# Hand-over from the row sweep to the column sweep, and the PSUM banks used for expert sums in the last region

A Trainium2 kernel in raw Bass, reviewed for correctness before it was run.

## The reference

~~~python
import numpy as np
import jax
import jax.numpy as jnp
def _softmax(x, axis=-1):
    return jax.nn.softmax(x, axis=axis)
def _gelu(x):
    return jax.nn.gelu(x, approximate=True)
def _silu(x):
    return jax.nn.silu(x)
def _sigmoid(x):
    return jax.nn.sigmoid(x)
def _layernorm(x, axis=-1, eps=1e-05):
    m = jnp.mean(x, axis=axis, keepdims=True)
    v = jnp.var(x, axis=axis, keepdims=True)
    return (x - m) / jnp.sqrt(v + eps)
def _scatter_add(tgt, idx, src, axis=0):
    return tgt.at[idx].add(src)
def _segment_sum(src, seg, n):
    return jax.ops.segment_sum(src, seg, n)
kernel_name = 'mk_metaformer_d1_conv_nchw128_r2_fd9990'
def setup_inputs(seed: int=0):
    np.random.seed(seed)
    _w = jnp.asarray
    def _rec_inputs():
        import jax
        import jax.numpy as jnp
        _gk = jax.random.key(seed)
        x = -0.0001142 + 0.9999 * jax.random.normal(jax.random.fold_in(_gk, 1), (16, 64, 36, 100), jnp.float32)
        return x
    x = _rec_inputs()
    def _L0_conv_setup():
        import jax, jax.numpy as jnp
        import numpy as np
        B, C, H, W = (16, 64, 36, 100)
        K, PAD = (9, 4)
        def conv1d(x, w):
            return jax.lax.conv_general_dilated(x, w, window_strides=(1,), padding=[(PAD, PAD)], dimension_numbers=('NCH', 'OIH', 'NCH'))
        def sweep_fwd(seq, w):
            def step(carry, row):
                new = row + jax.nn.relu(conv1d(carry, w))
                return (new, new)
            _, out = jax.lax.scan(step, seq[0], seq[1:])
            return jnp.concatenate([seq[:1], out], axis=0)
        def sweep_bwd(seq, w):
            rev = seq[::-1]
            def step(carry, row):
                new = row + jax.nn.relu(conv1d(carry, w))
                return (new, new)
            _, out = jax.lax.scan(step, rev[0], rev[1:-1])
            return jnp.concatenate([seq[:1], out[::-1], seq[-1:]], axis=0)
        key = jax.random.key(seed)
        kx, kd, ku, kr, kl = jax.random.split(key, 5)
        s = 0.03
        return {'x': jax.random.normal(kx, (B, C, H, W), jnp.float32), 'w_d': jax.random.normal(kd, (C, C, 1, K), jnp.float32) * s, 'w_u': jax.random.normal(ku, (C, C, 1, K), jnp.float32) * s, 'w_r': jax.random.normal(kr, (C, C, K, 1), jnp.float32) * s, 'w_l': jax.random.normal(kl, (C, C, K, 1), jnp.float32) * s}
    _L0_conv_all = _L0_conv_setup()
    _L0_conv_in = {k: v for k, v in _L0_conv_all.items() if k in ('w_d', 'w_u', 'w_r', 'w_l')}
    del _L0_conv_all
    def _L0_ffn_setup():
        import jax, jax.numpy as jnp
        import numpy as np
        B, N, D, C, E, K = (8, 4096, 64, 64, 8, 2)
        key = jax.random.key(seed)
        k0, k1, k2 = jax.random.split(key, 3)
        x = jax.random.normal(k0, (B, N, D), dtype=jnp.float32)
        router_w = jax.random.normal(k1, (D, E), dtype=jnp.float32) * 0.05
        router_b = jnp.zeros((E,), dtype=jnp.float32)
        expert_w = jax.random.normal(k2, (E, D, C), dtype=jnp.float32) * (1.0 / np.sqrt(D))
        expert_b = jnp.zeros((E, C), dtype=jnp.float32)
        return {'x': x, 'router_w': router_w, 'router_b': router_b, 'expert_w': expert_w, 'expert_b': expert_b}
    _L0_ffn_all = _L0_ffn_setup()
    _L0_ffn_in = {k: v for k, v in _L0_ffn_all.items() if k in ('router_w', 'router_b', 'expert_w', 'expert_b')}
    del _L0_ffn_all
    return {'x': x, 'L0_conv_w_d': _L0_conv_in['w_d'], 'L0_conv_w_u': _L0_conv_in['w_u'], 'L0_conv_w_r': _L0_conv_in['w_r'], 'L0_conv_w_l': _L0_conv_in['w_l'], 'L0_ffn_router_w': _L0_ffn_in['router_w'], 'L0_ffn_router_b': _L0_ffn_in['router_b'], 'L0_ffn_expert_w': _L0_ffn_in['expert_w'], 'L0_ffn_expert_b': _L0_ffn_in['expert_b']}
def reference(x, L0_conv_w_d, L0_conv_w_u, L0_conv_w_r, L0_conv_w_l, L0_ffn_router_w, L0_ffn_router_b, L0_ffn_expert_w, L0_ffn_expert_b):
    import jax
    import jax.numpy as jnp
    def _L0_conv_ref(x, w_d, w_u, w_r, w_l):
        import jax, jax.numpy as jnp
        import numpy as np
        B, C, H, W = (16, 64, 36, 100)
        K, PAD = (9, 4)
        def conv1d(x, w):
            return jax.lax.conv_general_dilated(x, w, window_strides=(1,), padding=[(PAD, PAD)], dimension_numbers=('NCH', 'OIH', 'NCH'))
        def sweep_fwd(seq, w):
            def step(carry, row):
                new = row + jax.nn.relu(conv1d(carry, w))
                return (new, new)
            _, out = jax.lax.scan(step, seq[0], seq[1:])
            return jnp.concatenate([seq[:1], out], axis=0)
        def sweep_bwd(seq, w):
            rev = seq[::-1]
            def step(carry, row):
                new = row + jax.nn.relu(conv1d(carry, w))
                return (new, new)
            _, out = jax.lax.scan(step, rev[0], rev[1:-1])
            return jnp.concatenate([seq[:1], out[::-1], seq[-1:]], axis=0)
        wd = w_d[:, :, 0, :]
        wu = w_u[:, :, 0, :]
        wr = w_r[:, :, :, 0]
        wl = w_l[:, :, :, 0]
        rows = jnp.transpose(x, (2, 0, 1, 3))
        rows = sweep_fwd(rows, wd)
        rows = sweep_bwd(rows, wu)
        x = jnp.transpose(rows, (1, 2, 0, 3))
        cols = jnp.transpose(x, (3, 0, 1, 2))
        cols = sweep_fwd(cols, wr)
        cols = sweep_bwd(cols, wl)
        return jnp.transpose(cols, (1, 2, 3, 0))
    def _L0_ffn_ref(x, router_w, router_b, expert_w, expert_b):
        import jax, jax.numpy as jnp
        import numpy as np
        B, N, D, C, E, K = (8, 4096, 64, 64, 8, 2)
        router_probs = jax.nn.softmax(x @ router_w + router_b, axis=-1)
        top_p, top_i = jax.lax.top_k(router_probs, K)
        top_p = top_p / jnp.sum(top_p, axis=-1, keepdims=True)
        expert_out = jnp.einsum('bnd,edc->bnec', x, expert_w) + expert_b
        gathered = jnp.take_along_axis(expert_out, top_i[..., None], axis=2)
        return jnp.einsum('bnk,bnkc->bnc', top_p, gathered)
    def _gn(v, G=32, eps=1e-05):
        B_, C_, H_, W_ = v.shape
        g = v.reshape(B_, G, C_ // G, H_, W_)
        m = jnp.mean(g, axis=(2, 3, 4), keepdims=True)
        s = jnp.var(g, axis=(2, 3, 4), keepdims=True)
        return ((g - m) / jnp.sqrt(s + eps)).reshape(v.shape)
    def _ln_c(v, eps=1e-06):
        m = jnp.mean(v, axis=1, keepdims=True)
        s = jnp.var(v, axis=1, keepdims=True)
        return (v - m) / jnp.sqrt(s + eps)
    def _ln_t(v, eps=1e-05):
        m = jnp.mean(v, axis=-1, keepdims=True)
        s = jnp.var(v, axis=-1, keepdims=True)
        return (v - m) / jnp.sqrt(s + eps)
    def _to_tokens(v):
        B_, C_, H_, W_ = v.shape
        return v.reshape(B_, C_, H_ * W_).transpose(0, 2, 1)
    def _from_tokens(t, like):
        B_, C_, H_, W_ = like.shape
        return t.transpose(0, 2, 1).reshape(B_, C_, H_, W_)
    x = x + _L0_conv_ref(_ln_c(x), L0_conv_w_d, L0_conv_w_u, L0_conv_w_r, L0_conv_w_l)
    t = _to_tokens(x)
    t = t + _L0_ffn_ref(_ln_t(t), L0_ffn_router_w, L0_ffn_router_b, L0_ffn_expert_w, L0_ffn_expert_b)
    x = _from_tokens(t, x)
    return x
_drawn_inputs = setup_inputs
def setup_inputs(seed=0):
    import zlib
    import numpy as np
    out = dict(_drawn_inputs(seed))
    spreads = {'L0_ffn_router_b': (0.0, 0.1), 'L0_ffn_expert_b': (0.0, 0.368)}
    factors = {}
    for name, (base, spread) in spreads.items():
        noise = np.random.default_rng([zlib.crc32(name.encode()), seed]).standard_normal(out[name].shape)
        drawn = base * np.exp(spread * noise) if base else spread * noise
        out[name] = jnp.asarray(drawn.astype(out[name].dtype))
    for name, factor in factors.items():
        out[name] = (out[name] * factor).astype(out[name].dtype)
    return out
~~~

## The kernel before

This version passed the check below.

Parts that the change does not touch are left out, as marked.

~~~python
from contextlib import ExitStack
import concourse.bass as bass
from concourse import mybir
F32 = mybir.dt.float32
F32R = mybir.dt.float32r
ALU = mybir.AluOpType
ACT = mybir.ActivationFunctionType
AX = mybir.AxisListType
def metaformer_kernel(nc, x, x_tok, x_col, w_d, w_u, w_r, w_l, router_w, router_b, expert_w, expert_b, out):
    HP, P, G, W, BG = out.shape
    B, C, H = G * BG, P // 2, 2 * HP
    E = expert_w.shape[0]
    WP = W // 2
    SH = w_d.shape[1]
    SHIFTS = [0, -1, 1, -2, 2]
    REG = B * W
    NV, NH = BG * WP, HP * BG
    CH = 4
    NC = REG // CH
    TN = 128
    TILES = -(-REG // TN)
    TAIL = REG - (TILES - 1) * TN
    NG = TILES * 2
    TC = 3
    NCK = -(-TILES // TC)
    TOKS = TILES * TN
    CLW = P + 2 * E
    BIG = 1.0e30
    ctx = ExitStack()
    with ctx:
        def sb(name, shape, dt=F32):
            return ctx.enter_context(nc.sbuf_tensor(name, shape, dt))
        def sem(name):
            return ctx.enter_context(nc.semaphore(name))
# ... lines 35 to 38 left out
        COLS = 5
        NBLK = W // COLS
# ... lines 41 to 47 left out
        NSM = NG * E
# ... lines 49 to 62 left out
        PT = [(0, 7), (7, TILES)]
# ... lines 64 to 88 left out
        twin = [ctx.enter_context(nc.psum_tensor(f"twin{i}", [P, 2, 512], F32)) for i in range(4)]
        banks = [twin[i // 2][:, i % 2] for i in range(8)]
        CONV = [0, 1]
        CEN0, VAR0 = [2, 3, 6, 7], [4, 5]
        FRONT = 2 * CH
        FLIP = [2, 1]
        SUMS, LOG, CTB = [4, 5], 6, 7
        PREP = [6, 7]
        EARLY_CT, EARLY_TB = [2, 3, 7], [4, 5]
        ACT_TILES = [(4, 6), (4, 6)]
        COPY_TILES = [(0, 1, 2, 5, 10, 11, 12), (0, 1, 2, 5, 10, 11)]
        LAST_ACT, LAST_COPY, LAST_WHOLE = (1, 4, 7, 9), (), (3, 6, 11)
        TERMS = [(0, 0), (0, 1), (1, 0)]
        LAG = 3
        QUAD = 4
        BC = 3
        BLOCK = 2 * REG // TN
# ... lines 106 to 108 left out
        REGIONS = [EARLY0, EARLY1[:-1], LATE0 + EARLY1[-1:], LATE1]
        for b in range(2, HP // 2):
            REGIONS += [list(range(b * BLOCK, b * BLOCK + BLOCK // 2 + 1)), list(range(b * BLOCK + BLOCK // 2 + 1, (b + 1) * BLOCK))]
        NR = len(REGIONS)
        FIRST_W = min(t * TN % (REG // G) // BG for r in REGIONS[0:2] for t in r)
        NT = [len(r) for r in REGIONS]
        NCH = [-(-t // TC) for t in NT]
        NBK = [-(-t // BC) for t in NT]
# ... lines 117 to 125 left out
        NGR = [len(groups(r)) for r in range(NR)]
        def tile_no(r):
            return sum(NT[:r])
        def chunk_no(r):
            return sum(NCH[:r])
        def back_no(r):
            return sum(NBK[:r])
        def group_no(r):
            return sum(NGR[:r])
        def act_tiles(r):
            return LAST_ACT if r == NR - 1 else ACT_TILES[r % 2]
        def copy_tiles(r):
            return LAST_COPY if r == NR - 1 else COPY_TILES[r % 2]
        def whole_tiles(r):
            return LAST_WHOLE if r == NR - 1 else ()
        def gated_with_act(r):
            return act_tiles(r) + copy_tiles(r)
        def pool_tiles(r, p):
            return tile_no(r) + sum(k not in whole_tiles(r) for k in range(p + 1))
        def act_gates(r, p):
            return sum(len(gated_with_act(k)) for k in range(r)) + sum(a <= p for a in gated_with_act(r))
        def stored_after(j):
            last = max((r, k) for r in range(NR) for k, (lo, hi) in enumerate(groups(r))
                       if any(j * REG < (t + 1) * TN and t * TN < (j + 1) * REG for t in REGIONS[r][lo:hi]))
            return group_no(last[0]) + last[1] + 1
        bias_row = banks[LOG][:, 2 * NSM + 3 * NG:2 * NSM + 3 * NG + E]
        def stage_of(n):
            k = n % (2 * BLOCK)
            return k % 6 if k < 30 else (k - 30) % 5
        def stage(r, p):
            return gated[stage_of(tile_no(r) + p)]
        def stage_age(r, p):
# ... lines 158 to 170 left out
        NCST = 4 + E + 3 + 1
        SMN = 17
        GAP_STEP = 8
        EX_STEP = 12
        TURN_AT = [[(7, 1), (8, 1), (9, 1), (10, 2), (12, 1)],
                   [(7, 1), (8, 1), (9, 1), (10, 2)]]
        COPY_AT = [[(7, 1), (8, 0), (9, 1), (11, 0), (11, 1)],
                   [(7, 0), (8, 0), (10, 0), (11, 0)]]
        VAR_AT = [[(8, 1), (8, 2), (9, 2), (11, 2), (12, 2)],
                   [(8, 0), (8, 2), (9, 2), (11, 0)]]
        INV_AT = [[(9, 1), (9, 1), (10, 0), (12, 1), (12, 1)],
                   [(8, 0), (8, 1), (11, 1), (11, 1)]]
        SCALE_AT = [[(9, 0), (9, 1), (10, 1), (12, 1), (12, 1)],
                   [(9, 0), (11, 0), (11, 1), (11, 1)]]
        BACK_AT = [[(0, 2), (2, 2), (3, 2), (5, 1)],
                   [(1, 2), (3, 0), (3, 2), (5, 1), (6, 1)]]
        HIGH_AT = [[(1, 0), (2, 0), (4, 0), (5, 0)],
                   [(1, 0), (3, 0), (3, 0), (5, 0), (5, 1)]]
        LOW_AT = [[(1, 1), (3, 0), (3, 2), (5, 2)],
                   [(2, 0), (3, 0), (4, 0), (5, 1), (6, 1)]]
        STEP_AT = [[(2, 2), (3, 1), (4, 0), (4, 2), (5, 1), (6, 0), (7, 0), (8, 0), (8, 1), (9, 1), (10, 0), (11, 0), (11, 0), (11, 1), (11, 2), (12, 1), (12, 2)],
                   [(2, 1), (2, 2), (3, 0), (3, 2), (4, 0), (4, 2), (5, 2), (6, 1), (6, 2), (8, 0), (9, 0), (9, 1), (9, 2), (10, 2), (11, 0), (11, 2), (11, 2)]]
        S0 = 2 * W - 2 - 28
        FRONTS = [(0, c) for c in range(NCH[0])] + [(1, c) for c in range(NCH[1])]
        TURN_STEP = [0, 1, 2, 3, 4, 9, 10, 11, 12]
        BACK_STEP = [4, 5, 6, 7, 8]
        VAR_STEP = [1, 2, 3, 4, 5, 10, 11, 12, 13]
        SCALE_STEP = [2, 3, 4, 5, 6, 11, 12, 13, 14]
        LOW_STEP = [5, 6, 7, 8, 9]
        GATE_STEP = [(8, 0), (9, 0), (10, 1), (11, 1), (12, 1), (13, 1), (14, 0), (14, 1), (15, 0), (15, 1), (16, 0), (16, 1),
                     (17, 0), (17, 1), (18, 0), (18, 1), (19, 0)]
        EXP_AT = [(11, 0), (7, 1)]
# ... lines 203 to 208 left out
        XPART = [(0, 1), (1, 2), (2, 4), (4, 6), (6, 8)]
# ... lines 210 to 226 left out
        s_ln3 = sem("s_ln3")
        s_rs = sem("s_rs")
        s_sc = sem("s_sc")
        s_tt = sem("s_tt")
        s_ev = sem("s_ev")
        s_ln = sem("s_ln")
        s_r = sem("s_r")
        s_xn = sem("s_xn")
        s_h = [sem(f"s_h{g}") for g in range(G)]
        s_l = [sem(f"s_l{g}") for g in range(G)]
        s_mm = [sem(f"s_mm{g}") for g in range(G)]
        s_new = [sem(f"s_new{g}") for g in range(G)]
        s_trv = sem("s_trv")
        s_tra = sem("s_tra")
        s_k = [sem(f"s_k{g}") for g in range(G)]
        s_hm = [sem(f"s_hm{g}") for g in range(G)]
        s_xc = [sem("s_xc0"), sem("s_xc1")]
        s_cb = [sem(f"s_cb{g}") for g in range(G)]
        s_ct = sem("s_ct")
        s_sq2 = sem("s_sq2")
        s_cp = sem("s_cp")
        s_vr = sem("s_vr")
        s_ln2 = sem("s_ln2")
        s_r2 = sem("s_r2")
        s_xn2 = sem("s_xn2")
# ... lines 252 to 265 left out
        def _(sp):
# ... lines 267 to 278 left out
            for q in range(2):
                half = slice(q * C, (q + 1) * C)
                sp.dma_start(ew[half, 0:E * C].rearrange("p (e c) -> p e c", e=E),
                              expert_w.rearrange("e d c -> d e c")).then_inc(s_eraw, 16)
                sp.dma_start(ew[half, E * C:], router_w).then_inc(s_eraw, 16)
            sp.dma_start(eb[:, 0:E * C],
                          expert_b.rearrange("(o e) c -> o (e c)", o=1).broadcast_to([P, E * C])).then_inc(s_eraw, 16)
# ... lines 286 to 301 left out
            for j in sorted(range(HP - 1), key=stored_after):
                sp.wait_ge(s_o, 2 + stored_after(j))
                for g in range(G):
                    sp.dma_start(out[j, :, g], cols[:, j, g]).then_inc(s_out, 16)
            flat = out[HP - 1].rearrange("p g w b -> p (g w b)")
            begin = 0
            for g, (lo, hi) in enumerate(groups(NR - 1)):
                end = (REGIONS[NR - 1][hi - 1] + 1) * TN - (HP - 1) * REG
                sp.wait_ge(s_o, 2 + group_no(NR - 1) + g + 1)
                sp.dma_start(flat[:, begin:end], act_buf[:, (HP - 1) * REG + begin:(HP - 1) * REG + end]).then_inc(s_out, 16)
                begin = end
            sp.wait_ge(s_out, (HP - 1) * 32 + len(groups(NR - 1)) * 16)
        @block.gpsimd
        def _(pool):
            nc.gpsimd.memset(ident[:, :], 0.0).then_inc(s_id0, 1)
            pool.wait_ge(s_id0, 1)
            nc.gpsimd.affine_select(out=ident[:, :], in_=ident[:, :], compare_op=ALU.not_equal, fill=1.0,
# ... lines 319 to 321 left out
            def centre(n, slot, part):
                k = 2 * (PT[part][1] - PT[part][0])
                xs = by_group(by_token[slot][part])
                pool.wait_ge(s_mn, n + 1)
                nc.gpsimd.tensor_tensor(xs, xs, tmean[part].unsqueeze(2).to_broadcast([P, k, C]), ALU.add).then_inc(s_ce, 1)
            def scale(n, slot, part):
                k = 2 * (PT[part][1] - PT[part][0])
# ... lines 329 to 337 left out
            def copy_back(u, i, slot, w):
                for g in range(G):
                    pool.wait_ge(s_k[g], u + 1)
                    nc.gpsimd.tensor_tensor(cols[:, :, g, w], kbuf[:, g], x_blk[:, slot, i, g], ALU.add).then_inc(s_cb[g], 1)
            def columns(k, slot, visit, count=COLS):
                pool.wait_ge(s_xc[slot], 16 * visit)
                for i in range(count):
                    copy_back(k * COLS + (W - 1 + i), i, slot, k * -COLS + (W - 1 - i))
            def scale_tokens(r, c, half=None):
                n, b, k = chunk_no(r) + c, (chunk_no(r) + c) % 2, len(tiles_of(c, r))
                inv = stat[:, 2, b, 0:2 * k].rearrange("p (t q) -> p t q", q=2).unsqueeze(3)
# ... lines 349 to 359 left out
            UNROLLED = (S0 - W + 1) // (2 * COLS) * 2
# ... lines 361 to 365 left out
            for k in range(UNROLLED, NBLK):
                pool.wait_ge(s_xc[k % 2], 16 * (k // 2 + 1))
                for i in range(COLS):
                    u, w = k * COLS + W - 1 + i, W - 1 - k * COLS - i
                    for g in range(G):
# ... lines 371 to 373 left out
                        else:
                            t = cols[:, :, g, 0]
                            nc.gpsimd.tensor_tensor(t, t, x_blk[:, 1, COLS - 1, g], ALU.add).then_inc(s_cb[g], 1)
                        for m, step in enumerate(SCALE_STEP):
                            if step == u - S0:
                                scale_tokens(*FRONTS[m], half=g)
            def pair_sums(r, p):
# ... lines 381 to 386 left out
                if p in copy_tiles(r):
# ... lines 388 to 390 left out
                    return
                nc.gpsimd.tensor_tensor(buf[:, 0:4], buf[:, 0:4], buf[:, 4:8], ALU.add).then_inc(s_ps, 1)
            def region(r, now, front):
                for p in range(NT[r]):
# ... lines 395 to 403 left out
        def _(act):
            act.dma_start(raw_w[:, 0], w_d).then_inc(s_wd, 16)
            nc.scalar.preload_act_table_set("natural_log_exp_and_others")
            def token_means(n, part):
                act.wait_ge(s_ms, n + 1)
                if later(n - 1):
                    act.wait_ge(s_ce, n - 1)
                act.activation(tmean[part], tsum[part], ACT.Copy, scale=-1.0 / C).then_inc(s_mn, 1)
            def token_squares(n, slot, part):
                act.wait_ge(s_ce, n + 1)
# ... lines 414 to 423 left out
            def evict(n, j, part):
                lo, hi = PT[part][0] * P, min(PT[part][1] * P, REG)
                act.wait_ge(s_tt, n + 1)
                act.activation(act_buf[:, :].rearrange("p (j r) -> p j r", j=HP)[:, j, lo:hi], twin[FLIP[part]][:, :, :].rearrange("p b n -> p (b n)")[:, 0:hi - lo],
                               ACT.Copy).then_inc(s_ev, 1)
            def first_rows(g):
                act.wait_ge(s_xn, 3 + g)
                act.activation(carry[:, 0, g], rows[:, 0, g], ACT.Copy).then_inc(s_h[g], 1)
            act.wait_ge(s_cst, NCST)
            act.wait_ge(s_wd, 16)
            act.activation(vw[:, 0, 0], raw_w[:, 0], ACT.Copy).then_inc(s_wh, 1)
            def square_front(k):
                act.wait_ge(s_d, k + 1)
                act.activation(early[:, 0, k % 4], banks[CEN0[k % 4]][:, 0:NC], ACT.Square).then_inc(s_sq, 1)
            def inv_std_front(k):
                act.wait_ge(s_v, k + 1)
                if k >= 4:
                    act.wait_ge(s_xn, k - 1)
                act.activation(early[:, 1, k % 4], banks[VAR0[k % 2]][:, 0:NC], ACT.Ln, bias=eps_c[:, 0:1]).then_inc(s_ln, 1)
                act.wait_ge(s_ln, k + 1)
                act.activation(early[:, 2, k % 4], early[:, 1, k % 4], ACT.Exp, scale=-0.5).then_inc(s_r, 1)
            def down_round(t, g):
                act.wait_ge(s_new[g], t)
                act.activation(carry[:, 0, g], rows[:, t, g], ACT.Copy).then_inc(s_h[g], 1)
            def down_pair(i, slot, now=True):
                n = 2 * i
# ... lines 450 to 495 left out
            act.wait_ge(s_wu, 16)
            act.activation(vw[:, 1, 0], raw_w[:, 1], ACT.Copy).then_inc(s_wh, 1)
            with act.Fori(1, HP // 2 - 1) as i:
                for slot in range(2):
                    down_pair(2 * i + slot, slot)
            down_pair(HP - 2, 0, now=False)
            for g in range(G):
                down_round(H - 1, g)
            def round_row(t, par, q):
                for g in range(G):
                    act.wait_ge(s_new[g], t)
                    act.activation(carry[:, 0, g], new_row[:, par, q, g], ACT.Copy).then_inc(s_h[g], 1)
            def move_cross(j, par):
                for g in range(G):
                    for q in range(2):
                        dst = cols[q * C:(q + 1) * C, j, g].rearrange("p (w a) b -> p w a b", a=2)[:, :, 1 - q]
                        src = new_row[(1 - q) * C:(2 - q) * C, par, q, g].rearrange("p (w b) -> p w b", b=BG)
                        act.activation(dst, src, ACT.Copy).then_inc(s_tra, 1)
            round_row(H, 1, 0)
            act.wait_ge(s_trv, G)
            move_cross(HP - 1, 1)
            with act.Fori(0, (HP - 2) // 2) as i:
                for par in range(2):
                    t = 4 * i + 2 * par + H + 1
                    round_row(t, par, 1)
                    round_row(t + 1, par, 0)
                    move_cross(HP - 2 - par - 2 * i, par)
            round_row(2 * H - 3, 0, 1)
            for g in range(G):
                act.wait_ge(s_new[g], 2 * H - 2)
            move_cross(0, 0)
            def copy_back(u, w):
                for g in range(G):
                    act.wait_ge(s_k[g], u + 1)
                    act.activation(cols[:, :, g, w], kbuf[:, g], ACT.Copy).then_inc(s_cb[g], 1)
            with act.Fori(1, W - 1) as u:
                copy_back(u, u)
            def copy_tokens(r, c, bank=CTB):
                n, b, k = chunk_no(r) + c, (chunk_no(r) + c) % 2, len(tiles_of(c, r))
                src = banks[bank][:, 0:TC * CLW].rearrange("p (t n) -> p t n", t=TC)[:, 0:k]
                act.wait_ge(s_ct, n + 1)
                if later(n - 1):
                    act.wait_ge(s_vr, n - 1)
                if r > 0:
                    last = min(TC * c + k, NT[r - 1]) - 1
                    act.wait_ge(s_tb, back_no(r - 1) + last // BC + 1)
                act.activation(sqt[:, b, 0:k], src[:, :, 0:P], ACT.Square).then_inc(s_sq2, 1)
                act.activation(tl[c][:, 0:k], src, ACT.Copy).then_inc(s_cp, 1)
            def inv_std_tokens(r, c):
                n, b, k = chunk_no(r) + c, (chunk_no(r) + c) % 2, len(tiles_of(c, r))
# ... lines 546 to 550 left out
                act.activation(stat[:, 2, b, 0:2 * k], stat[:, 1, b, 0:2 * k], ACT.Exp, scale=-0.5).then_inc(s_r2, 1)
            def first_part(r, c, bank=CTB):
                n, k = back_no(r) + c, len(back_of(c, r))
                act.wait_ge(s_tb, n + 1)
# ... lines 555 to 561 left out
            def gate_odd(r, p):
# ... lines 563 to 567 left out
                if p in copy_tiles(r):
                    src = result(r, p)[:, 1, :].rearrange("p (e c) -> p e c", e=E)
                    act.activation(stage(r, p)[:, :, C:P], src, ACT.Copy).then_inc(s_ga, 1)
                    return
                for e in range(E):
                    last = act.activation(stage(r, p)[:, e, C:P], result(r, p)[:, 1, e * C:(e + 1) * C],
                                          ACT.Copy, scale=gate[r % 2][:, 2 * p + 1, e:e + 1])
                last.then_inc(s_ga, 1)
            def region(r, now, front):
                q = r % 2
# ... lines 578 to 609 left out
        def _(dve):
            nc.vector.memset(best[:, :, :], 0.0).then_inc(s_xn, 2)
            nc.vector.memset(void[:, 0:1], 0.0).then_inc(s_o, 2)
            nc.vector.memset(void[:, 1:2], 0.0).then_inc(s_tra, 1)
            for g in range(G):
                nc.vector.memset(void[:, 2 + g:3 + g], 0.0).then_inc(s_cb[g], 1)
            for q in range(2):
                for a in range(2):
                    nc.vector.memset(mean_w[q * C:(q + 1) * C, a * C:(a + 1) * C],
                                     1.0 / C if a == q else 0.0).then_inc(s_cst, 1)
            for e in range(E):
                nc.vector.memset(rank_w[:, :, e], float(E - e)).then_inc(s_cst, 1)
# ... lines 622 to 625 left out
            dve.wait_ge(s_cst, 4)
            nc.vector.tensor_tensor(center_w[:, :], ident[:, :], mean_w[:, :], ALU.subtract).then_inc(s_cst, 1)
            dve.wait_ge(s_cst, NCST)
            def low_weights(k):
                dve.wait_ge(s_wh, k + 1)
                nc.vector.tensor_tensor(vw[:, k, 1], raw_w[:, k], vw[:, k, 0].bitcast(F32), ALU.subtract).then_inc(s_wv, 1)
            def normalise_front(k):
                dve.wait_ge(s_r, k + 1)
                nc.vector.tensor_tensor(rows[:, k // G, k % G], banks[CEN0[k % 4]][:, 0:NC], early[:, 2, k % 4], ALU.mult).then_inc(s_xn, 1)
            def token_sums(n, slot, part, visit):
                dve.wait_ge(s_xt[slot][part], 16 * visit)
                if later(n - 1):
                    dve.wait_ge(s_mn, n - 1)
                nc.vector.tensor_reduce(tsum[part], by_token[slot][part].rearrange("p (k c) -> p k c", c=C), AX.X, ALU.add).then_inc(s_ms, 1)
            def square_sums_front(n, part):
                dve.wait_ge(s_sq3, n + 1)
                if later(n - 1):
                    dve.wait_ge(s_rs, n - 1)
                nc.vector.tensor_reduce(tsq[part], squares[part].rearrange("p (k c) -> p k c", c=C), AX.X, ALU.add).then_inc(s_sv, 1)
            low_weights(0)
            for g in range(G):
# ... lines 647 to 650 left out
            def down_step(t, g, between):
                row = rows[:, t, g]
                dve.wait_ge(s_mm[g], t)
                nc.vector.scalar_tensor_tensor(row, banks[CONV[g]][:, 0:NV], 0.0, row, ALU.max, ALU.add).then_inc(s_new[g], 1)
                between()
                dve.wait_ge(s_h[g], t + 1)
# ... lines 657 to 682 left out
            dve.wait_ge(s_eraw, 6 * 16)
            nc.vector.tensor_tensor(ew[:, 0:E * C], ew[:, 0:E * C], banks[PREP[0]][:, 0:E * C], ALU.subtract).then_inc(s_em, 1)
            nc.vector.tensor_tensor(ew[:, E * C:], ew[:, E * C:], banks[PREP[1]][:, 0:E], ALU.subtract).then_inc(s_em, 1)
            dve.wait_ge(s_em, 2)
            nc.vector.scalar_tensor_tensor(ew[:, 0:E * C], eb[:, 0:E * C], 1.0 / C, ew[:, 0:E * C], ALU.mult, ALU.add).then_inc(s_em, 1)
            nc.vector.memset(cl_w[:, P:], 0.0).then_inc(s_em, 1)
            dve.wait_ge(s_em, 4)
            nc.vector.tensor_copy(em[:, 0], ew[:, 0:E * C]).then_inc(s_em, 1)
            for q in range(2):
                half = slice(q * C, (q + 1) * C)
                nc.vector.tensor_copy(cl_w[half, P + q * E:P + (q + 1) * E], ew[half, E * C:]).then_inc(s_em, 1)
            nc.vector.tensor_copy(bias_row, eb[:, E * C:]).then_inc(s_em, 1)
            dve.wait_ge(s_em, 8)
# ... lines 696 to 699 left out
            down_pair(HP - 2, 0, 0, now=False)
            dve.wait_ge(s_ev, 2 * (HP - 2))
            for g in range(G):
                down_step(H - 1, g, lambda: None)
            def up_step(t, h, par, q):
                for g in range(G):
                    dve.wait_ge(s_mm[g], t)
                    nc.vector.scalar_tensor_tensor(new_row[:, par, q, g], banks[CONV[g]][:, 0:NV], 0.0, rows[:, h, g],
                                                   ALU.max, ALU.add).then_inc(s_new[g], 1)
                    dve.wait_ge(s_h[g], t + 1)
                    nc.vector.tensor_tensor(carry[:, 1, g], new_row[:, par, q, g],
                                            carry[:, 0, g].bitcast(F32), ALU.subtract).then_inc(s_l[g], 1)
            def move_same(j, par):
                for g in range(G):
                    for q in range(2):
                        half = slice(q * C, (q + 1) * C)
                        dst = cols[half, j, g].rearrange("p (w a) b -> p w a b", a=2)[:, :, q]
                        src = new_row[half, par, q, g].rearrange("p (w b) -> p w b", b=BG)
                        nc.vector.tensor_copy(dst, src).then_inc(s_trv, 1)
            PM = 2 * G
            for g in range(G):
                nc.vector.tensor_copy(new_row[:, 1, 1, g], rows[:, H - 1, g]).then_inc(s_trv, 1)
            up_step(H, H - 2, 1, 0)
            dve.wait_ge(s_trv, G)
            move_same(HP - 1, 1)
            with dve.Fori(0, (HP - 2) // 2) as i:
                h_odd = [i * -4 + (H - 3 - 2 * par) for par in range(2)]
                h_even = [i * -4 + (H - 4 - 2 * par) for par in range(2)]
                for par in range(2):
                    t = 4 * i + 2 * par + H + 1
                    if par == 1:
                        dve.wait_ge(s_tra, PM * (2 * i + 1) + 1)
                    else:
                        dve.wait_ge(s_tra, PM * 2 * i + 1)
                    up_step(t, h_odd[par], par, 1)
                    up_step(t + 1, h_even[par], par, 0)
                    move_same(HP - 2 - par - 2 * i, par)
            dve.wait_ge(s_tra, PM * (HP - 2) + 1)
            up_step(2 * H - 3, 1, 0, 1)
            for g in range(G):
                nc.vector.tensor_copy(new_row[:, 0, 0, g], rows[:, 0, g]).then_inc(s_new[g], 1)
            for g in range(G):
                dve.wait_ge(s_new[g], 2 * H - 2)
            move_same(0, 0)
            dve.wait_ge(s_tra, PM * HP + 1)
            dve.wait_ge(s_trv, G + PM * HP)
            for g in range(G):
                nc.vector.tensor_copy(kbuf[:, g], cols[:, :, g, 0]).then_inc(s_k[g], 1)
            def square_sums(r, c):
                n, b, k = chunk_no(r) + c, (chunk_no(r) + c) % 2, len(tiles_of(c, r))
                dve.wait_ge(s_sq2, n + 1)
                if later(n - 1):
                    dve.wait_ge(s_ln2, n - 1)
                nc.vector.tensor_reduce(stat[:, 0, b, 0:2 * k], sqt[:, b, 0:k].rearrange("p t (q c) -> p (t q) c", q=2),
                                        AX.X, ALU.add).then_inc(s_vr, 1)
            def second_part(r, c, bank=CTB):
                n, k = back_no(r) + c, len(back_of(c, r))
                dve.wait_ge(s_th, n + 1)
                span = slice(BC * TN * c, BC * TN * c + TN * k)
                nc.vector.scalar_tensor_tensor(tok[:, r % 2, 1, span], banks[bank][:, 0:TN * k], 1.0, tok[:, r % 2, 0, span].bitcast(F32),
                                               ALU.add, ALU.subtract).then_inc(s_tl, 1)
            def spread(v, k):
                return v.unsqueeze(2).to_broadcast([P, k, E])
# ... lines 763 to 788 left out
            def softmax(r, k):
                if k == 0:
                    dve.wait_ge(s_xn2, chunk_no(r) + NCH[r])
                elif k == EX_STEP:
                    dve.wait_ge(s_ex, r + 1)
                if k > 0:
                    dve.wait_ge(s_sm, r * SMN + k)
                softmax_steps(r)[k]().then_inc(s_sm, 1)
            def col_step(u, w, also=None):
                for g in range(G):
                    dve.wait_ge(s_hm[g], u)
                    dve.wait_ge(s_cb[g], u)
                    nc.vector.scalar_tensor_tensor(kbuf[:, g], banks[CONV[g]][:, 0:NH].rearrange("p (j b) -> p j b", j=HP), 0.0,
                                                   cols[:, :, g, w], ALU.max, ALU.add).then_inc(s_k[g], 1)
                    if also is not None:
                        also(g)
            with dve.Fori(1, W) as u:
                col_step(u, u)
            with dve.Fori(W, S0) as u:
                w = u * -1 + (2 * W - 2)
                col_step(u, w)
            for u in range(S0, 2 * W - 2):
                def also(g):
                    for m, step in enumerate(VAR_STEP):
                        if (step, 0) == (u - S0, g):
                            square_sums(*FRONTS[m])
                    for c, step in enumerate(LOW_STEP):
                        if (step, 1) == (u - S0, g):
                            second_part(0, c, EARLY_TB[c % 2])
# ... lines 818 to 821 left out
            def gate_tile(r, p):
# ... lines 823 to 825 left out
                if later(n - age + 1):
                    dve.wait_ge(s_y, n - age + 1)
                dve.wait_ge(s_p, n + 1)
                qs = 1 if p in gated_with_act(r) else 2
                src = result(r, p)[:, 0:qs].rearrange("p q (e c) -> p q e c", e=E)
                scl = gate[r % 2][:, 2 * p:2 * p + qs].unsqueeze(3).to_broadcast([P, qs, E, C])
                dst = stage(r, p)[:, :, 0:qs * C].rearrange("p e (q c) -> p q e c", q=qs)
                nc.vector.tensor_tensor(dst, src, scl, ALU.mult).then_inc(s_g, 1)
            def add_out(r, g):
                lo, hi = groups(r)[g]
                dve.wait_ge(s_y, tile_no(r) + hi)
                dst = tokens_of(r, lo, hi).rearrange("p (t r n) -> p r t n", r=2, n=C)
                src = twin[SUMS[0] // 2][:, :, 0:(hi - lo) * C].rearrange("p r (t n) -> p r t n", n=C)
                nc.vector.tensor_tensor(dst, src, dst, ALU.add).then_inc(s_o, 1)
            def add_behind(r, p):
                for g, (lo, hi) in enumerate(groups(r)):
                    if hi - 1 + LAG == p:
                        add_out(r, g)
                if r > 0:
                    for g, (lo, hi) in enumerate(groups(r - 1)):
                        if hi - 1 + LAG == NT[r - 1] + p:
                            add_out(r - 1, g)
            def region(r, now, front):
                q = r % 2
                for p in range(NT[r]):
# ... lines 851 to 869 left out
        def _(pe):
            mm = nc.tensor.matmul
            def row_step(t, k, g):
# ... lines 873 to 881 left out
                if not isinstance(t, int) or t > 1:
                    taps(1, 0, False, False)
                    pe.wait_ge(s_l[g], t)
                    taps(0, 1, False, True).then_inc(s_mm[g], 1)
                else:
                    pe.wait_ge(s_wv, 1)
                    taps(1, 0, False, False)
                    pe.wait_ge(s_l[g], t)
                    taps(0, 1, False, True).then_inc(s_mm[g], 1)
            def center_front(k):
                pe.wait_ge(s_x[next(i for i, (lo, hi) in enumerate(XPART) if lo <= k < hi)], 16)
# ... lines 893 to 902 left out
            def turn(n, slot, part):
# ... lines 904 to 907 left out
                for p in range(lo, hi):
                    k = TAIL if p == TILES - 1 else TN
                    o = p - lo
                    last = mm(twin[FLIP[part]][:, o // 4, o % 4 * TN:o % 4 * TN + k], by_token[slot][part][0:k, o * P:(o + 1) * P],
                              ident[0:k, 0:k], start=True, stop=True, is_transpose=True)
                last.then_inc(s_tt, 1)
            def down_pair(i, slot):
                for m in range(CH):
# ... lines 916 to 938 left out
            mm(banks[PREP[0]][:, 0:E * C], mean_w[:, :], ew[:, 0:E * C], start=True, stop=True)
            mm(banks[PREP[1]][:, 0:E], mean_w[:, :], ew[:, E * C:], start=True, stop=True).then_inc(s_cmean, 1)
            with pe.Fori(1, HP // 2 - 1) as i:
                for slot in range(2):
# ... lines 943 to 947 left out
            with pe.Fori(H, 2 * H - 2) as t:
                for g in range(G):
                    row_step(t, 1, g)
            def tokens(r, c, bank=CTB):
                n = chunk_no(r) + c
                if r < 2:
# ... lines 954 to 960 left out
                else:
                    pe.wait_ge(s_tl, back_no(r))
                    if r == 2:
                        for g in range(G):
                            pe.wait_ge(s_cb[g], 2 * W - 1)
                for k, p in enumerate(tiles_of(c, r)):
                    last = mm(banks[bank][:, CLW * k:CLW * (k + 1)], tokens_of(r, p, p + 1), cl_w[:, :],
                              start=True, stop=True)
                last.then_inc(s_ct, 1)
            def channels(r, c, bank=CTB):
                back = back_of(c, r)
                pe.wait_ge(s_xn2, chunk_no(r) + back[-1] // TC + 1)
                if r == 0:
                    if c >= 2:
                        pe.wait_ge(s_tl, c - 1)
                elif c == 0:
                    pe.wait_ge(s_cp, chunk_no(r) + NCH[r])
                else:
                    pe.wait_ge(s_tl, back_no(r) + c)
                for k, p in enumerate(back):
                    last = mm(banks[bank][:, TN * k:TN * (k + 1)], tl[p // TC][:, p % TC, 0:P], ident[:, :],
                              start=True, stop=True, is_transpose=True)
                last.then_inc(s_tb, 1)
            def col_step(u, k):
                for g in range(G):
                    pe.wait_ge(s_k[g], u)
                    for si, s in enumerate(SHIFTS):
                        lo, hi = max(0, -s), min(HP, HP - s)
                        last = mm(banks[CONV[g]][:, lo * BG:hi * BG], hw[:, k, si],
                                  kbuf[:, g, lo + s:hi + s].rearrange("p j b -> p (j b)"),
                                  start=si == 0, stop=si == SH - 1)
                    last.then_inc(s_hm[g], 1)
            pe.wait_ge(s_wcol, 2 * 16)
            with pe.Fori(1, W) as u:
                col_step(u, 0)
            with pe.Fori(W, S0) as u:
                col_step(u, 1)
            pe.wait_ge(s_em, 9)
            for u in range(S0, 2 * W - 2):
                col_step(u, 1)
                for m, step in enumerate(TURN_STEP):
                    if step == u - S0:
                        tokens(*FRONTS[m], EARLY_CT[m % 3])
                for c, step in enumerate(BACK_STEP):
                    if step == u - S0:
                        channels(0, c, EARLY_TB[c % 2])
            def experts(r, p):
                span = slice(TN * p, TN * (p + 1))
                if p % BC == 0:
                    pe.wait_ge(s_tl, back_no(r) + p // BC + 1)
                n = tile_no(r) + p
                if n >= 2:
# ... lines 1013 to 1016 left out
                elif n == 1:
                    for g in range(G):
                        pe.wait_ge(s_k[g], 2 * W - 2)
                for k, (l, b) in enumerate(TERMS):
                    for q in range(2):
                        half = slice(q * C, (q + 1) * C)
                        last = mm(result(r, p)[:, q, 0:E * C], tok[half, r % 2, l, span], em[half, b],
                                  start=k == 0, stop=k == len(TERMS) - 1)
                last.then_inc(s_p, 1)
            def sum_experts(r, p):
                g, lo = next((g, lo) for g, (lo, hi) in enumerate(groups(r)) if lo <= p < hi)
                if p in whole_tiles(r):
                    pe.wait_ge(s_g, tile_no(r) + p + 1)
                else:
                    pe.wait_ge(s_ps, pool_tiles(r, p))
                if p == lo:
                    pe.wait_ge(s_o, group_no(r) + g + 2)
                col, count = (p - lo) * C, E if p in copy_tiles(r) + whole_tiles(r) else E // 2
                for e in range(count):
                    for h in range(2):
                        half = slice(h * C, (h + 1) * C)
                        last = mm(banks[SUMS[h]][:, col:col + C], stage(r, p)[half, e], ident[half, half],
                                  start=e == 0, stop=e == count - 1, is_transpose=True)
                last.then_inc(s_y, 1)
            def region(r, now, front):
                q = r % 2
                for p in range(NT[r]):
                    for place in range(3):
                        if place == 1:
                            experts(r, p)
                        elif place == 2:
                            if p >= LAG:
                                sum_experts(r, p - LAG)
                            elif r > 0:
# ... lines 1051 to 1061 left out
_INS = ['x', 'x_tok', 'x_col', 'L0_conv_w_d', 'L0_conv_w_u', 'L0_conv_w_r', 'L0_conv_w_l',
        'L0_ffn_router_w', 'L0_ffn_router_b', 'L0_ffn_expert_w', 'L0_ffn_expert_b']
GROUPS_OF_BATCH = 2
# ... lines 1065 to 1068 left out
def lay_tokens(np, x, tile=128):
# ... lines 1070 to 1073 left out
    return np.ascontiguousarray(v.transpose(0, 2, 1, 3)).reshape(h // 2 - 2, tile, -1)
def lay_columns(np, x, cols=5):
    b, c, h, w = x.shape
    v = x[:, :, :, ::-1].reshape(GROUPS_OF_BATCH, b // GROUPS_OF_BATCH, c, h // 2, 2, w // cols, cols).transpose(5, 4, 2, 6, 0, 3, 1)
# ... lines 1078 to 1093 left out
def kernel(**inputs):
# ... lines 1095 to 1100 left out
    for name in _INS:
# ... lines 1102 to 1111 left out
        args.append(nc.dram_tensor(name, a.shape, mybir.dt.from_np(a.dtype), kind="ExternalInput").ap())
    b, c, h, w = shape
    laid = [h // 2, 2 * c, GROUPS_OF_BATCH, w, b // GROUPS_OF_BATCH]
    args.append(nc.dram_tensor("result", laid, F32, kind="ExternalOutput").ap())
# ... lines 1116 to 1119 left out
~~~

## The change

The change shortens two serial stretches. The first column step no longer waits until row pair 0 has been fully moved into `cols`. `kbuf` is filled from `cols[:, 1:HP]` and straight from `new_row`, and the moves for pair 0 run behind it under new semaphores `s_row0` and `s_kx`. In the last region, odd groups of expert sums go to the idle banks `LOG` and `CTB`, so TensorE can sum one group while VectorE adds out the previous one.

~~~diff
--- before.py
+++ after.py
@@ -139,8 +139,10 @@
         def whole_tiles(r):
             return LAST_WHOLE if r == NR - 1 else ()
         def gated_with_act(r):
             return act_tiles(r) + copy_tiles(r)
+        def sum_banks(r, g):
+            return [LOG, CTB] if r == NR - 1 and g % 2 else SUMS
         def pool_tiles(r, p):
             return tile_no(r) + sum(k not in whole_tiles(r) for k in range(p + 1))
         def act_gates(r, p):
             return sum(len(gated_with_act(k)) for k in range(r)) + sum(a <= p for a in gated_with_act(r))
@@ -235,8 +237,10 @@
         s_h = [sem(f"s_h{g}") for g in range(G)]
         s_l = [sem(f"s_l{g}") for g in range(G)]
         s_mm = [sem(f"s_mm{g}") for g in range(G)]
         s_new = [sem(f"s_new{g}") for g in range(G)]
+        s_row0 = sem("s_row0")
+        s_kx = [sem(f"s_kx{g}") for g in range(G)]
         s_trv = sem("s_trv")
         s_tra = sem("s_tra")
         s_k = [sem(f"s_k{g}") for g in range(G)]
         s_hm = [sem(f"s_hm{g}") for g in range(G)]
@@ -504,14 +508,19 @@
             def round_row(t, par, q):
                 for g in range(G):
                     act.wait_ge(s_new[g], t)
                     act.activation(carry[:, 0, g], new_row[:, par, q, g], ACT.Copy).then_inc(s_h[g], 1)
+            def cross(j, par, g, q):
+                dst = cols[q * C:(q + 1) * C, j, g].rearrange("p (w a) b -> p w a b", a=2)[:, :, 1 - q]
+                src = new_row[(1 - q) * C:(2 - q) * C, par, q, g].rearrange("p (w b) -> p w b", b=BG)
+                act.activation(dst, src, ACT.Copy).then_inc(s_tra, 1)
             def move_cross(j, par):
                 for g in range(G):
                     for q in range(2):
-                        dst = cols[q * C:(q + 1) * C, j, g].rearrange("p (w a) b -> p w a b", a=2)[:, :, 1 - q]
-                        src = new_row[(1 - q) * C:(2 - q) * C, par, q, g].rearrange("p (w b) -> p w b", b=BG)
-                        act.activation(dst, src, ACT.Copy).then_inc(s_tra, 1)
+                        cross(j, par, g, q)
+            def first_place(g):
+                act.wait_ge(s_new[g], 2 * H - 3)
+                act.activation(kbuf[C:P, g, 0], new_row[0:C, 0, 1, g, 0:BG], ACT.Copy).then_inc(s_kx[g], 1)
             round_row(H, 1, 0)
             act.wait_ge(s_trv, G)
             move_cross(HP - 1, 1)
             with act.Fori(0, (HP - 2) // 2) as i:
@@ -519,12 +528,15 @@
                     t = 4 * i + 2 * par + H + 1
                     round_row(t, par, 1)
                     round_row(t + 1, par, 0)
                     move_cross(HP - 2 - par - 2 * i, par)
-            round_row(2 * H - 3, 0, 1)
-            for g in range(G):
-                act.wait_ge(s_new[g], 2 * H - 2)
-            move_cross(0, 0)
+            act.wait_ge(s_row0, G)
+            cross(0, 0, 0, 0)
+            first_place(0)
+            cross(0, 0, 0, 1)
+            first_place(1)
+            cross(0, 0, 1, 0)
+            cross(0, 0, 1, 1)
             def copy_back(u, w):
                 for g in range(G):
                     act.wait_ge(s_k[g], u + 1)
                     act.activation(cols[:, :, g, w], kbuf[:, g], ACT.Copy).then_inc(s_cb[g], 1)
@@ -708,15 +720,17 @@
                                                    ALU.max, ALU.add).then_inc(s_new[g], 1)
                     dve.wait_ge(s_h[g], t + 1)
                     nc.vector.tensor_tensor(carry[:, 1, g], new_row[:, par, q, g],
                                             carry[:, 0, g].bitcast(F32), ALU.subtract).then_inc(s_l[g], 1)
+            def same(j, par, g, q):
+                half = slice(q * C, (q + 1) * C)
+                dst = cols[half, j, g].rearrange("p (w a) b -> p w a b", a=2)[:, :, q]
+                src = new_row[half, par, q, g].rearrange("p (w b) -> p w b", b=BG)
+                nc.vector.tensor_copy(dst, src).then_inc(s_trv, 1)
             def move_same(j, par):
                 for g in range(G):
                     for q in range(2):
-                        half = slice(q * C, (q + 1) * C)
-                        dst = cols[half, j, g].rearrange("p (w a) b -> p w a b", a=2)[:, :, q]
-                        src = new_row[half, par, q, g].rearrange("p (w b) -> p w b", b=BG)
-                        nc.vector.tensor_copy(dst, src).then_inc(s_trv, 1)
+                        same(j, par, g, q)
             PM = 2 * G
             for g in range(G):
                 nc.vector.tensor_copy(new_row[:, 1, 1, g], rows[:, H - 1, g]).then_inc(s_trv, 1)
             up_step(H, H - 2, 1, 0)
@@ -734,18 +748,30 @@
                     up_step(t, h_odd[par], par, 1)
                     up_step(t + 1, h_even[par], par, 0)
                     move_same(HP - 2 - par - 2 * i, par)
             dve.wait_ge(s_tra, PM * (HP - 2) + 1)
-            up_step(2 * H - 3, 1, 0, 1)
             for g in range(G):
-                nc.vector.tensor_copy(new_row[:, 0, 0, g], rows[:, 0, g]).then_inc(s_new[g], 1)
-            for g in range(G):
-                dve.wait_ge(s_new[g], 2 * H - 2)
-            move_same(0, 0)
-            dve.wait_ge(s_tra, PM * HP + 1)
-            dve.wait_ge(s_trv, G + PM * HP)
-            for g in range(G):
-                nc.vector.tensor_copy(kbuf[:, g], cols[:, :, g, 0]).then_inc(s_k[g], 1)
+                nc.vector.tensor_copy(new_row[:, 0, 0, g], rows[:, 0, g]).then_inc(s_row0, 1)
+            def last_row(g):
+                dve.wait_ge(s_mm[g], 2 * H - 3)
+                nc.vector.scalar_tensor_tensor(new_row[:, 0, 1, g], banks[CONV[g]][:, 0:NV], 0.0, rows[:, 1, g],
+                                               ALU.max, ALU.add).then_inc(s_new[g], 1)
+            def first_column(g):
+                nc.vector.tensor_copy(kbuf[:, g, 1:HP], cols[:, 1:HP, g, 0])
+                nc.vector.tensor_copy(kbuf[0:C, g, 0], new_row[0:C, 0, 0, g, 0:BG]).then_inc(s_k[g], 1)
+            last_row(0)
+            dve.wait_ge(s_row0, G)
+            dve.wait_ge(s_tra, PM * (HP - 1) + 1)
+            dve.wait_ge(s_trv, G + PM * (HP - 1))
+            first_column(0)
+            first_column(1)
+            same(0, 0, 0, 0)
+            dve.wait_ge(s_new[0], 2 * H - 3)
+            same(0, 0, 0, 1)
+            last_row(1)
+            same(0, 0, 1, 0)
+            dve.wait_ge(s_new[1], 2 * H - 3)
+            same(0, 0, 1, 1)
             def square_sums(r, c):
                 n, b, k = chunk_no(r) + c, (chunk_no(r) + c) % 2, len(tiles_of(c, r))
                 dve.wait_ge(s_sq2, n + 1)
                 if later(n - 1):
@@ -797,13 +823,17 @@
             def col_step(u, w, also=None):
                 for g in range(G):
                     dve.wait_ge(s_hm[g], u)
                     dve.wait_ge(s_cb[g], u)
+                    if isinstance(u, int) and u == 1:
+                        dve.wait_ge(s_tra, PM * (HP - 1) + 1 + 2 * (g + 1))
+                        dve.wait_ge(s_trv, G + PM * (HP - 1) + 2 * (g + 1))
                     nc.vector.scalar_tensor_tensor(kbuf[:, g], banks[CONV[g]][:, 0:NH].rearrange("p (j b) -> p j b", j=HP), 0.0,
                                                    cols[:, :, g, w], ALU.max, ALU.add).then_inc(s_k[g], 1)
                     if also is not None:
                         also(g)
-            with dve.Fori(1, W) as u:
+            col_step(1, 1)
+            with dve.Fori(2, W) as u:
                 col_step(u, u)
             with dve.Fori(W, S0) as u:
                 w = u * -1 + (2 * W - 2)
                 col_step(u, w)
@@ -834,9 +864,9 @@
             def add_out(r, g):
                 lo, hi = groups(r)[g]
                 dve.wait_ge(s_y, tile_no(r) + hi)
                 dst = tokens_of(r, lo, hi).rearrange("p (t r n) -> p r t n", r=2, n=C)
-                src = twin[SUMS[0] // 2][:, :, 0:(hi - lo) * C].rearrange("p r (t n) -> p r t n", n=C)
+                src = twin[sum_banks(r, g)[0] // 2][:, :, 0:(hi - lo) * C].rearrange("p r (t n) -> p r t n", n=C)
                 nc.vector.tensor_tensor(dst, src, dst, ALU.add).then_inc(s_o, 1)
             def add_behind(r, p):
                 for g, (lo, hi) in enumerate(groups(r)):
                     if hi - 1 + LAG == p:
@@ -983,16 +1013,19 @@
                 last.then_inc(s_tb, 1)
             def col_step(u, k):
                 for g in range(G):
                     pe.wait_ge(s_k[g], u)
+                    if isinstance(u, int) and u == 1:
+                        pe.wait_ge(s_kx[g], 1)
                     for si, s in enumerate(SHIFTS):
                         lo, hi = max(0, -s), min(HP, HP - s)
                         last = mm(banks[CONV[g]][:, lo * BG:hi * BG], hw[:, k, si],
                                   kbuf[:, g, lo + s:hi + s].rearrange("p j b -> p (j b)"),
                                   start=si == 0, stop=si == SH - 1)
                     last.then_inc(s_hm[g], 1)
             pe.wait_ge(s_wcol, 2 * 16)
-            with pe.Fori(1, W) as u:
+            col_step(1, 0)
+            with pe.Fori(2, W) as u:
                 col_step(u, 0)
             with pe.Fori(W, S0) as u:
                 col_step(u, 1)
             pe.wait_ge(s_em, 9)
@@ -1029,14 +1062,16 @@
                     pe.wait_ge(s_g, tile_no(r) + p + 1)
                 else:
                     pe.wait_ge(s_ps, pool_tiles(r, p))
                 if p == lo:
-                    pe.wait_ge(s_o, group_no(r) + g + 2)
+                    pe.wait_ge(s_o, group_no(r) + g + (1 if r == NR - 1 and g > 0 else 2))
+                    if r == NR - 1 and g == 1:
+                        pe.wait_ge(s_tl, back_no(NR))
                 col, count = (p - lo) * C, E if p in copy_tiles(r) + whole_tiles(r) else E // 2
                 for e in range(count):
                     for h in range(2):
                         half = slice(h * C, (h + 1) * C)
-                        last = mm(banks[SUMS[h]][:, col:col + C], stage(r, p)[half, e], ident[half, half],
+                        last = mm(banks[sum_banks(r, g)[h]][:, col:col + C], stage(r, p)[half, e], ident[half, half],
                                   start=e == 0, stop=e == count - 1, is_transpose=True)
                 last.then_inc(s_y, 1)
             def region(r, now, front):
                 q = r % 2
~~~

## The check

The check is the build for the chip, then a run in the instruction-level simulator with its race detector on. The run must end, and the outputs must be finite and agree with the reference within bounds. The ways it can end:

A. it passes
B. a data race: two accesses to the same memory (SBUF, PSUM or DRAM) that nothing orders, a PSUM bank conflict among them
C. a semaphore race: a wait that different increments can meet, or an increment or clear that is not ordered with a wait and can change what the wait sees
D. deadlock or hang: instructions wait on each other for ever, whether the build finds the cycle, the simulator stops, or the run times out
E. NaN or inf turns up in an output or on the way
F. wrong values: finite, but they differ from the reference by more than the check allows
G. a read of memory that was never written or still holds another tile's data, or an access out of bounds
H. the build refuses the kernel: no space, an operand or instruction that the hardware rules do not allow, or a check of the builder such as low-precision accumulation
I. the chip stops the program with an error

## The review, before the run

Numbers: H=36, HP=18, G=2, W=100, PM=4, 2H-3=69. `rows` and `cols` are 115,200 bytes per partition each, so they must share `act_buf`. `cols[:, 0, 0]` then covers `rows[:, 0]`, and `cols[:, 0, 1]` covers `rows[:, 1]`.

**Row counts.** `up_step` now ends at t=68, which brings `s_h` and `s_l` to 69. That is all `row_step(69)` needs. `last_row` brings `s_new` to 69, and no visible wait asks for 70 any more.

**`new_row[:, 0]` reuse.** `dve.wait_ge(s_tra, PM * (HP - 2) + 1)` covers the cross moves of pairs 17 down to 2. Pair 2 was the last user of par 0. Safe.

**Overwriting `rows[:, 0]`.** Both writers of `cols[:, 0, 0]` wait for `s_row0` to reach G, so the two copies out of `rows[:, 0]` are complete. Safe.

**Overwriting `rows[:, 1]`.** ScalarE writes `cols[:, 0, 1]` only after `first_place(1)`, which waits for `s_new[1]` at 69. `s_new[0]` was waited for earlier. VectorE issues `same(0, 0, 1, 0)` right after `last_row(1)` with no wait between them. The copy overwrites part of `rows[:, 1, 1]`, which `last_row(1)` reads. This is write-after-read on one in-order engine. It does not read a fresh result, because its source `new_row[:, 0, 0, 1]` is covered by `s_row0`. The next copy does read a fresh result, and it has `dve.wait_ge(s_new[1], 2 * H - 3)`.

**`kbuf`.** VectorE writes places 1 to 17 and the lower half of place 0. ScalarE writes `kbuf[C:P, g, 0]`, which is disjoint. The source is right: row 1 at w=0 lies in `new_row[0:C, 0, 1, g, 0:BG]`. The first copy in `first_column` has no increment. The second copy's `s_k` follows it on the same queue, as `gate_odd` already relies on for ScalarE. TensorE waits for both `s_k` and `s_kx`. VectorE's first overwrite of `kbuf` waits for `s_hm`.

**Conv banks.** `s_k[1]` is raised before `last_row(1)` reads bank 1. TensorE still cannot overwrite that bank early, because `s_kx[1]` follows `s_new[1]`. Bank 0 is covered by `s_k[0]`, which comes after `last_row(0)`.

**First column step.** `s_tra` is 69 before pair 0 and `s_trv` is 70. The added waits ask for 71 and 73, and for 72 and 74. These match the issue order on ScalarE and VectorE. The peeled u=1 plus `Fori(2, W)` gives the old trip count on both engines.

**Hang.** ScalarE reaches the second cross move before it blocks on `s_new[1]`. `last_row(1)` needs only `row_step(69, 1)`, which TensorE issues before any column step. There is no cycle.

**Last-region banks.** `sum_banks` gives 6 and 7, and `add_out` reads `twin[3]`, the same pair. For g=1 the relaxed `s_o` wait means every earlier region has been added out. For g=2 it means group 0 has been added out of banks 4 and 5, and for g=3 that group 1 has left banks 6 and 7.

Bank 7's last readers are covered by `pe.wait_ge(s_tl, back_no(NR))`, since `second_part` waits for ScalarE's `s_th`. Bank 6's softmax work on VectorE precedes `gate_tile`, and its `s_g` reaches TensorE directly or through `s_ps`. `bias_row` has no user left. Starting a transpose clears written-bits for the whole bank, as the Trainium skill's PSUM page states, but earlier column ranges are already complete.

**Shapes and numerics.** Copy shapes agree, the values are unchanged, and three more semaphores are harmless.

**Least trust.** The weakest place is the unwaited overwrite of `rows[:, 1, 1]` by `same(0, 0, 1, 0)`, if the detector does not accept same-engine write-after-read order. Next comes any left-out loader that took `s_k >= 1` as proof that `new_row` or `carry` was free, because that is no longer implied.

Chances: A 0.66, B 0.20, C 0.02, D 0.05, E 0.01, F 0.03, G 0.01, H 0.02, I 0.00.

Forecast: A

## The result

The version failed with a data race.

~~~text
RaceCondition: Single-core race (core 0)
WRITE(act_buf) without proper synchronization with prior op READ(act_buf) which is DVE instruction #458, but this WRITE is only synchronized with DVE instructions through #451.
Prior Instruction I-4427 : DVE TensorScalarPtr wait:S[s_mm1]>=69 out=[dt.float32@scratch_set+1200:[[3296, 128], [1, 400]]] in=[dt.float32@twin0_set+512:[[1024, 128], [1, 400]], 0, dt.float32@act_buf_set+1200:[[28800, 128], [1, 400]]] op0=AluOpType.max reverse0=False op1=AluOpType.add reverse1=False apply_transpose=False is_tensor_scalar_addr=False is_scalar_tensor_tensor=True is_tensor_tensor_scan=False negate_second_output=False  update:S[s_new1]++1
Current Instruction I-4428 : DVE TensorCopy out=[dt.float32@act_buf_set+800:[[28800, 64], [16, 50], [1, 8]]] in=[dt.float32@scratch_set+400:[[3296, 64], [1, 400]]]  update:S[s_trv]++1
~~~

## The repair

A later version passed the same check. Against the failing version:

~~~diff
--- before.py
+++ after.py
@@ -762,20 +762,20 @@
             dve.wait_ge(s_row0, G)
             dve.wait_ge(s_tra, PM * (HP - 1) + 1)
             dve.wait_ge(s_trv, G + PM * (HP - 1))
             first_column(0)
             first_column(1)
             same(0, 0, 0, 0)
             dve.wait_ge(s_new[0], 2 * H - 3)
             same(0, 0, 0, 1)
             last_row(1)
+            dve.wait_ge(s_new[1], 2 * H - 3)
             same(0, 0, 1, 0)
-            dve.wait_ge(s_new[1], 2 * H - 3)
             same(0, 0, 1, 1)
             def square_sums(r, c):
                 n, b, k = chunk_no(r) + c, (chunk_no(r) + c) % 2, len(tiles_of(c, r))
                 dve.wait_ge(s_sq2, n + 1)
                 if later(n - 1):
                     dve.wait_ge(s_ln2, n - 1)
                 nc.vector.tensor_reduce(stat[:, 0, b, 0:2 * k], sqt[:, b, 0:k].rearrange("p t (q c) -> p (t q) c", q=2),
                                         AX.X, ALU.add).then_inc(s_vr, 1)
             def second_part(r, c, bank=CTB):
~~~

## Why

The fault is a missing completion wait between two neighbouring VectorE instructions. `last_row(1)` reads `rows[:, 1, 1]`. The next copy, `same(0, 0, 1, 0)`, writes `cols[0:C, 0, 1]`, which overlaps those bytes of `act_buf`.

The addresses in the message show the overlap. The prior instruction reads `act_buf_set+1200:[[28800, 128], [1, 400]]`, which is elements 1200 to 1599 on all 128 partitions. The current instruction writes `act_buf_set+800:[[28800, 64], [16, 50], [1, 8]]`: 50 runs of 8 elements, 16 apart, on partitions 0 to 63. Run 25 starts at 800 + 25 × 16 = 1200. Runs 25 to 49 therefore fall inside the range being read, which is 200 of its 400 floats on each of 64 partitions.

The instruction numbers show which wait was the last to count. Counting compute instructions back from #458, `last_row(1)`:

- #457 is `same(0, 0, 0, 1)` and #456 is `same(0, 0, 0, 0)`.
- #455 and #454 are `first_column(1)`.
- #453 and #452 are `first_column(0)`.
- #451 is `last_row(0)`.

"Only synchronized with DVE instructions through #451" is thus exactly the reach of `dve.wait_ge(s_new[0], 2 * H - 3)`, which `last_row(0)` satisfies. The wait on `s_mm1` at 69 adds nothing later. TensorE raises it after waiting for `s_l[1]`, which VectorE raised in `up_step` before `last_row(0)`.

The wait that would cover #458, `dve.wait_ge(s_new[1], 2 * H - 3)`, stands one line too late, between `same(0, 0, 1, 0)` and `same(0, 0, 1, 1)`. There it protects the second copy, which reads the fresh `new_row[:, 0, 1, 1]`. The first copy takes its source from `new_row[:, 0, 0, 1]`, which `s_row0` covers, so it needs no further wait for its input. It needs one for its destination.

The version before had no such gap. It waited for `s_new[g]` at `2 * H - 2` for both groups before `move_same(0, 0)`, so both reads of row 1 were complete before any copy into pair 0.

The lower half of the same destination, elements 800 to 1199, is `rows[:, 1, 0]`. `last_row(0)` read it, and the `s_new[0]` wait covers that, so the message names only #458. On ScalarE, `first_place(1)` waits for `s_new[1]` before `cross(0, 0, 1, 0)` and `cross(0, 0, 1, 1)`.

The repair moves that one wait above `same(0, 0, 1, 0)`. The copy then starts only after `last_row(1)` has completed and raised `s_new[1]` to 69. Since the wait still precedes `same(0, 0, 1, 1)`, the second copy keeps its protection. This is real ordering, with no access hidden from the check.

Nothing else changed. The `sum_banks` change, `s_kx`, the peeled `col_step(1, 1)`, and the first copy of `first_column`, which has no increment, are all in the version that passed. None of them is at fault under this check.

The evidence does not settle whether values ever came out wrong. The run stopped at the race.

## On a chip

Not settled: the Trainium skill's VectorE page measures stale same-engine read-after-write without a semaphore, but gives no measurement of a later instruction overwriting what an earlier one is still reading. By that page's model of held instructions this copy is not held behind `last_row(1)`, because both start in quadrant 0 on their SBUF operands, so it could start before the other finishes. If its writes did overtake the reads, part of row 1 for group 1 would be computed from row 0's values and the output would be silently wrong; nothing shown says that they do.

## The review in hindsight

The review found the exact place and put it first under least trust, but forecast A with B at 0.20. The step that went wrong is "This is write-after-read on one in-order engine. It does not read a fresh result". It took issue order as enough for the overwrite and looked for a covering wait only for the copy's source.

The review leaned on in-order completion for the uncounted copy in `first_column`, and the check accepted that. That argument concerns a later increment vouching for an earlier instruction, and someone still waits on the increment. Between `last_row(1)` and `same(0, 0, 1, 0)` nobody waits on anything.

The diff gave the answer. The removed lines waited for `s_new[g]` of both groups before `move_same(0, 0)`, so the passing kernel ordered these reads before these writes. In the new lines the last wait ahead of the copy on a VectorE increment is on `s_new[0]`, which reaches no further than `last_row(0)`; the later wait on `s_mm[1]` does not reach past that. The review had already worked out that `cols[:, 0, 1]` covers `rows[:, 1]`, and had noted that ScalarE waits for `s_new[1]` before writing there. Demanding the same wait of VectorE's own copy, which the review saw had none, would have turned the forecast to B.

## What to carry to other kernels

When a block of waits is split up so that moves can run earlier, list for each move what it overwrites as well as what it reads, and find the last wait that covers each. Where two tensors share one buffer, do this in element offsets. This race detector wants a completion wait or an explicit drain for write-after-read even between neighbouring compute instructions of VectorE. A wait placed for one copy's input may also have been guarding another copy's destination.
